# A change to a kernel

A Trainium2 kernel in Tile. Each change is traced through the code before it is run; then its result is given, and at the end why.

## The inputs

From the reference program:

~~~python
kernel_name = 'mk_hybrid_d1_jaxref_r4_de6e15'
~~~

The reference program's inputs, by name, type and shape:

~~~text
L0_attn_a_x: float32 [8, 512, 256]
L0_attn_a_ln1_g: float32 [256]
L0_attn_a_ln1_b: float32 [256]
L0_attn_a_ln2_g: float32 [256]
L0_attn_a_ln2_b: float32 [256]
L0_attn_a_rms_w: float32 [256]
L0_attn_a_in_proj_w: float32 [256, 512]
L0_attn_a_conv_w: float32 [256, 4]
L0_attn_a_conv_b: float32 [256]
L0_attn_a_x_proj_w: float32 [256, 96]
L0_attn_a_dt_proj_w: float32 [64, 256]
L0_attn_a_dt_proj_b: float32 [256]
L0_attn_a_A_log: float32 [256, 16]
L0_attn_a_D_param: float32 [256]
L0_attn_a_out_proj_w: float32 [256, 256]
L0_attn_a_ffn_w1: float32 [256, 1024]
L0_attn_a_ffn_b1: float32 [1024]
L0_attn_a_ffn_w2: float32 [1024, 256]
L0_attn_a_ffn_b2: float32 [256]
L0_attn_b_w_att_val: float32 [16, 16, 16]
L0_attn_b_wv_w: float32 [256, 256]
L0_attn_b_wv_b: float32 [256]
L0_attn_b_out_w: float32 [256, 256]
L0_attn_b_out_b: float32 [256]
L0_ffn_wf: float32 [256, 256]
L0_ffn_uf: float32 [256, 256]
L0_ffn_bf: float32 [256]
L0_ffn_wi: float32 [256, 256]
L0_ffn_ui: float32 [256, 256]
L0_ffn_bi: float32 [256]
L0_ffn_wc: float32 [256, 256]
L0_ffn_uc: float32 [256, 256]
L0_ffn_bc: float32 [256]
L0_ffn_wo: float32 [256, 256]
L0_ffn_uo: float32 [256, 256]
L0_ffn_bo: float32 [256]
L0_ffn_in_c: float32 [256]
~~~

## The kernel

This version passes the check below. Parts that the changes do not touch are left out, as marked.

~~~python
from contextlib import ExitStack
import concourse.bass as bass
import concourse.tile as tile
from concourse import mybir
from concourse._compat import with_exitstack
from concourse.bass import ts
from concourse.masks import make_identity
F32 = mybir.dt.float32
AF = mybir.ActivationFunctionType
ALU = mybir.AluOpType
AX = mybir.AxisListType
PSUM = bass.MemoryType.PSUM
P = 128
B = 8
L = 512
E = 256
KC = E // P
TC = L // P
NS = 16
CG = P // NS
UNITS = E // CG
QR = 4
HC = 8
KCONV = 4
R = 64
FF = 4 * E
FC = FF // P
H = 16
DH = E // H
HP = 32
HG = P // HP
G = H // HG
EPS = 1e-5
_VECS = [
# ... lines 35 to 49 left out
_ROWS = ["ln1_g", "ln1_b", "ffn_b2"]
# ... lines 51 to 53 left out
def token_stats(cx, x, name):
    nc = cx.nc
    n = x.shape[1]
    st = cx.small.tile([P, TC, 6], F32, tag="st", name=f"st_{name}")
    mv = cx.small.tile([P, TC, 2], F32, tag="mv", name=f"mv_{name}")
    for c in range(n):
        nc.vector.bn_stats(st[:, c, :], x[:, c, :])
    for c in range(n):
        nc.vector.bn_aggr(mv[:, c, :], st[:, c, :])
    return mv[:, :n, :]
def inv_sqrt(cx, v, scales, name):
    nc = cx.nc
    n, m = len(scales), v.shape[1]
    ve = cx.small.tile([P, n * TC], F32, tag=f"ve{n}", name=f"ve_{name}")
    r = cx.small.tile([P, n * TC], F32, tag=f"rs{n}", name=f"rs_{name}")
    for i, (scale, eps) in enumerate(scales):
        nc.vector.tensor_scalar(ve[:, ts(i, m)], v, scale, eps, ALU.mult, ALU.add)
    nc.gpsimd.tensor_tensor(r[:, : n * m], ve[:, : n * m], cx.neg_half[:, : n * m], ALU.pow)
    return r[:, : n * m].rearrange("p (n c) -> p n c", n=n)
def layernorm_scales(cx, x, name, scales=((1.0, EPS),)):
    nc = cx.nc
    m = x.shape[1]
    mv = token_stats(cx, x, name)
    neg = cx.small.tile([P, TC], F32, tag="neg", name=f"neg_{name}")
    nc.vector.tensor_scalar_mul(neg[:, :m], mv[:, :, 0], -1.0)
    r = inv_sqrt(cx, mv[:, :, 1], scales, name)
    nb = cx.small.tile([P, len(scales), TC], F32, tag=f"nb{len(scales)}", name=f"nb_{name}")
    for i in range(len(scales)):
        nc.gpsimd.tensor_mul(nb[:, i, :m], neg[:, :m], r[:, i, :])
    return [(r[:, i, :], nb[:, i, :m]) for i in range(len(scales))]
def normalize(cx, out, x, scales):
    r, nb = scales
    for c in range(x.shape[1]):
        cx.nc.scalar.activation(
            out[:, c, :], x[:, c, :], AF.Identity, bias=nb[:, c : c + 1], scale=r[:, c : c + 1]
        )
def to_channels(cx, src, k, ps, chunks=range(TC)):
    for i, c in enumerate(chunks):
        cx.nc.tensor.transpose(ps[:, ts(c, P)], src[:, i, ts(k, P)], cx.ident)
    return ps
def part_of(half):
    if half is None:
        return "", slice(0, L), slice(0, TC)
    tokens, chunks = (slice(half * n // 2, (half + 1) * n // 2) for n in (L, TC))
    return "." + "ab"[half], tokens, chunks
def load_a(cx, w):
# ... lines 100 to 102 left out
    a.in_proj = pool.tile([P, KC, 2 * E], F32, name="w_in")
    nc.sync.dma_start(a.in_proj, w["in_proj"].rearrange("(k p) m -> p k m", p=P))
    nc.sync.dma_start(cx.X[1], w["x"][1].rearrange("(c p) d -> p c d", p=P))
    a.x_proj = pool.tile([P, KC, R + 2 * NS], F32, name="w_x")
    nc.sync.dma_start(a.x_proj, w["x_proj"].rearrange("(k p) m -> p k m", p=P))
    a.dt_proj = pool.tile([R, E], F32, name="w_dt")
    nc.sync.dma_start(a.dt_proj, w["dt_proj"])
    a.out_proj = pool.tile([P, KC, E], F32, name="w_op")
    nc.sync.dma_start(a.out_proj, w["out_proj"].rearrange("(k p) m -> p k m", p=P))
    a.w1 = pool.tile([P, KC, FF], F32, name="w_1")
    nc.sync.dma_start(a.w1, w["w1"].rearrange("(k p) m -> p k m", p=P))
    a.w2 = pool.tile([P, FC, E], F32, name="w_2")
# ... lines 115 to 118 left out
    a.A = pool.tile([P, UNITS], F32, name="neg_a")
    nc.scalar.activation(a.A, cx.v["A_log"], AF.Exp)
    nc.vector.tensor_scalar_mul(a.A, a.A, -1.0)
    a.sum = pool.tile([P, QR, HP], F32, name="sum")
    nc.gpsimd.memset(a.sum, 0.0)
    for r in range(QR):
        nc.vector.tensor_reduce(
            a.sum[:, r, r * CG : (r + 1) * CG],
            cx.ident.rearrange("p (s c) -> p c s", s=NS),
            AX.X,
            ALU.add,
        )
    return a
def mamba_in(cx, a, t, b):
# ... lines 133 to 135 left out
    def stats():
        t.x = cx.X[b]
        t.outer, t.inner = layernorm_scales(cx, t.x, n, ((1.0, EPS), (1.0 + EPS, EPS * EPS)))
    def center(half):
        if not half:
            t.h = cx.tok.tile([P, TC, E], F32, tag="hh", bufs=1, name=f"h_{n}")
        cs = part_of(half)[2]
        r, nb = t.inner
        normalize(cx, t.h[:, cs, :], t.x[:, cs, :], (r[:, cs], nb[:, cs]))
    def affine(half):
        cs = part_of(half)[2]
        h = t.h[:, cs, :]
        side.tensor_mul(h, h, cx.rows3["ln1_g"][:, cs, :])
        side.tensor_add(h, h, cx.rows3["ln1_b"][:, cs, :])
    def square(half):
        if not half:
            t.ms = cx.small.tile([P, TC], F32, tag="ms", name=f"ms_{n}")
            t.sq = cx.ch.tile([P, E], F32, tag="sq", bufs=1, name=f"sq_{n}")
        for c in range(TC)[part_of(half)[2]]:
            nc.scalar.activation(t.sq, t.h[:, c, :], AF.Square, accum_out=t.ms[:, c : c + 1])
    def rms():
        t.rms = inv_sqrt(cx, t.ms, ((1.0 / E, EPS),), f"{n}_r")
    def outer():
        t.u = cx.tok.tile([P, TC, E], F32, tag="u", bufs=3, name=f"u_{n}")
        normalize(cx, t.u, t.x, t.outer)
    def residual():
        side.tensor_add(t.u, t.u, t.h)
    def scale(half):
        for c in range(TC)[part_of(half)[2]]:
            nc.scalar.activation(
                t.h[:, c, :], t.h[:, c, :], AF.Copy, scale=t.rms[:, 0, c : c + 1]
            )
        if half:
            return
        t.hT = cx.ch.tile([P, KC, L], F32, tag="T", bufs=3, name=f"hT_{n}")
        t.xc = cx.ch.tile([P, KC, L], F32, tag="xc", name=f"xc_{n}")
        t.zs = cx.ch.tile([P, KC, L], F32, tag="zs", name=f"zs_{n}")
    def turn(k):
        ps = cx.psum.tile([P, L], F32, tag="mm", name=f"ps_hT_{n}_{k}")
        t.ps["turn", k] = to_channels(cx, t.h, k, ps)
    def turn_(k):
        ps = t.ps["turn", k]
        nc.scalar.activation(t.hT[:, k, :], ps, AF.Copy, scale=v["rms_w"][:, k : k + 1])
    def proj(m):
        ps = cx.psum.tile([P, L], F32, tag="mm", name=f"ps_in_{n}_{m}")
        for k in range(KC):
            nc.tensor.matmul(
                ps, a.in_proj[:, k, ts(m, P)], t.hT[:, k, :], start=(k == 0), stop=(k == KC - 1)
            )
        t.ps["proj", m] = ps
    def proj_(m):
        nc.scalar.activation(
            t.xc[:, m, :],
            t.ps["proj", m],
            AF.Identity,
            bias=v["conv_b"][:, m : m + 1],
            scale=v["conv_w"][:, (m + 1) * KCONV - 1 : (m + 1) * KCONV],
        )
    def conv(k):
        for j in range(KCONV - 1):
            back = KCONV - 1 - j
            nc.vector.scalar_tensor_tensor(
                t.xc[:, k, back:],
                t.ps["proj", k][:, : L - back],
                v["conv_w"][:, k * KCONV + j : k * KCONV + j + 1],
                t.xc[:, k, back:],
                ALU.mult,
                ALU.add,
            )
    def silu_z():
        for k in range(KC):
            nc.scalar.activation(t.zs[:, k, :], t.ps["proj", KC + k], AF.Silu)
    def silu_x():
        nc.scalar.activation(t.xc, t.xc, AF.Silu)
    def xproj():
        ps = cx.psum.tile([P, L], F32, tag="mm", name=f"ps_x_{n}")
        for k in range(KC):
            nc.tensor.matmul(
                ps[: R + 2 * NS, :],
                a.x_proj[:, k, :],
                t.xc[:, k, :],
                start=(k == 0),
                stop=(k == KC - 1),
            )
        t.ps["xproj"] = ps
    def xproj_():
        ps = t.ps["xproj"]
        t.dbc = cx.ch.tile([R + 2 * NS, L], F32, tag="dbc", bufs=1, name=f"dbc_{n}")
        nc.scalar.copy(t.dbc, ps[: R + 2 * NS, :])
        t.bc_d = cx.dram.tile([2 * NS, L], F32, tag="bc", name=f"bc_{n}")
        nc.scalar.dma_start(t.bc_d, t.dbc[R : R + 2 * NS, :])
        t.dl = cx.ch.tile([P, KC, L], F32, tag="dl", bufs=1, name=f"dl_{n}")
        t.e = cx.tok.tile([P, KC, L], F32, tag="h", name=f"e_{n}")
    def dt(m):
        t.ps["dt", m] = ps = cx.psum.tile([P, L], F32, tag="mm", name=f"ps_dt_{n}_{m}")
        nc.tensor.matmul(ps, a.dt_proj[:, ts(m, P)], t.dbc[:R, :], start=True, stop=True)
    def dt_(m):
        ps = t.ps["dt", m]
        bias = v["dt_b"][:, m : m + 1]
        nc.scalar.activation(t.dl[:, m, :], ps, AF.Relu, bias=bias)
        nc.scalar.activation(t.e[:, m, :], ps, AF.Abs, bias=bias)
    def rows():
        t.B = cx.bcast.tile([P, L], F32, tag="B", name=f"B_{n}")
        t.C = cx.bcast.tile([P, L], F32, tag="C", bufs=1, name=f"C_{n}")
        for i, to in enumerate((t.B, t.C)):
            nc.sync.dma_start(
                to, t.bc_d[i * NS : (i + 1) * NS, :].unsqueeze(1).to_broadcast([NS, CG, L])
            )
    def take_c():
        t.Cp = cx.psum.tile([P, L], F32, tag="C", bufs=1, name=f"Cp_{n}")
        nc.vector.tensor_copy(t.Cp, t.C)
    def silu_xk(k):
        nc.scalar.activation(t.xc[:, k, :], t.xc[:, k, :], AF.Silu)
    def soft_exp(k):
        if not k:
            t.w = cx.tok.tile([P, KC, L], F32, tag="h", name=f"w_{n}")
        e, w = (x[:, chunk(k), :] for x in (t.e, t.w))
        nc.scalar.activation(e, e, AF.Exp, scale=-1.0)
        nc.scalar.activation(w, e, AF.Identity, bias=cx.one)
        nc.scalar.activation(w, w, AF.Identity, bias=cx.minus)
    def soft_rest(k):
        dl, e, w = (x[:, chunk(k), :] for x in (t.dl, t.e, t.w))
        side.tensor_sub(e, w, e)
        side.tensor_sub(dl, dl, e)
    def soft_ln(k):
        w = t.w[:, chunk(k), :]
        nc.scalar.activation(w, w, AF.Ln, bias=cx.one)
    def soft(k):
        if not k:
            t.dx = cx.ch.tile([P, KC, L], F32, tag="dx", bufs=1, name=f"dx_{n}")
        dl, w, dx, xc = (x[:, chunk(k), :] for x in (t.dl, t.w, t.dx, t.xc))
        nc.vector.tensor_add(dl, dl, w)
        nc.vector.tensor_mul(dx, dl, xc)
    def store(what, k):
        if not k:
            d = cx.dram.tile([KC, P, L], F32, tag=what, name=f"{what}_dram_{n}")
            setattr(t, what + "_d", d)
        to, x = (
            y[:, chunk(k), :]
            for y in (getattr(t, what + "_d").rearrange("k p l -> p k l"), getattr(t, what))
        )
        nc.sync.dma_start(to, x)
    def chunk(k):
        return slice(0, KC) if k is None else slice(k, k + 1)
    pieces = {
        f.__name__: f
        for f in (
            stats, rms, outer, residual, silu_z, silu_x, xproj, xproj_, rows, take_c,
        )
    }
    for half in (None, 0, 1):
        for f in (center, affine, square, scale):
            pieces[f.__name__ + part_of(half)[0]] = lambda f=f, half=half: f(half)
    for k in (None, 0, 1):
        on = "" if k is None else f".{k}"
        for f in (soft_exp, soft_rest, soft_ln, soft):
            pieces[f.__name__ + on] = lambda f=f, k=k: f(k)
        for what in ("dl", "dx"):
            pieces[f"store_{what}{on}"] = lambda what=what, k=k: store(what, k)
        if on:
            pieces["silu_x" + on] = lambda k=k: silu_xk(k)
    for name, f, count in (("turn", turn, KC), ("proj", proj, 2 * KC), ("conv", conv, KC), ("dt", dt, KC)):
        for i in range(count):
            pieces[f"{name}{i}"] = lambda f=f, i=i: f(i)
    for name, f in (("turn", turn_), ("proj", proj_), ("dt", dt_)):
        for i in range(KC):
            pieces[f"{name}{i}_"] = lambda f=f, i=i: f(i)
    return pieces
def unit_channels(u):
    return u // 16, u % 4, u // 4 % 4
def load_unit(cx, t, b, u, what):
    k, j, r = unit_channels(u)
    pair = getattr(t, what + "_rep")
    if u % 2 == 0:
        pair[u // 2] = cx.rep.tile(
            [P, 2, L], F32, tag=what, bufs=3, name=f"{what}_rep_a{b}_{u}"
        )
    c0 = j * HP + r * CG
    src = getattr(t, what + "_d")[k, c0 : c0 + CG, :]
    cx.nc.sync.dma_start(
        pair[u // 2][:, u % 2, :], src.unsqueeze(0).to_broadcast([NS, CG, L])
    )
def decay(cx, a, t, b, u):
    t.da[u] = cx.psum.tile([P, L], F32, tag="da", bufs=3, name=f"da_a{b}_{u}")
    cx.nc.scalar.activation(
        t.da[u], t.dl_rep[u // 2][:, u % 2, :], AF.Exp, scale=a.A[:, u : u + 1]
    )
def increments(cx, t, b, pair):
    t.bx[pair] = cx.scan.tile([P, 2, L], F32, tag="bx", bufs=3, name=f"bx_a{b}_{pair}")
    cx.nc.gpsimd.tensor_mul(
        t.bx[pair], t.dx_rep[pair], t.B.unsqueeze(1).to_broadcast([P, 2, L])
    )
def scan_pair(cx, t, b, pair):
    units = (2 * pair, 2 * pair + 1)
    for u in units:
        t.hc[u] = cx.scan.tile([P, L], F32, tag="hc", bufs=HC, name=f"hc_a{b}_{u}")
        cx.nc.vector.tensor_tensor_scan(
            t.hc[u], t.da[u], t.bx[pair][:, u % 2, :], 0.0, ALU.mult, ALU.add
        )
    for u in units:
        cx.nc.vector.tensor_mul(t.hc[u], t.hc[u], t.Cp)
def sum_states(cx, a, t, b, quad):
    k, r = quad // QR, quad % QR
    if r == 0:
        t.y[k] = cx.psum.tile([P, L], F32, tag="y", bufs=1, name=f"y_a{b}_{k}")
    for j in range(4):
        cx.nc.tensor.matmul(
            t.y[k][head(j), :],
            a.sum[:, r, :],
            t.hc[4 * quad + j],
            start=(r == 0),
            stop=(r == QR - 1),
        )
def mamba_out(cx, a, t, b):
    nc, v = cx.nc, cx.v
    n = f"o{b}"
    def gate_out(k):
        nc.vector.scalar_tensor_tensor(
            t.y[k], t.xc[:, k, :], v["D"][:, k : k + 1], t.y[k], ALU.mult, ALU.add
        )
        nc.vector.tensor_mul(t.zs[:, k, :], t.zs[:, k, :], t.y[k])
    def proj(i):
        c0 = 2 * i
        ps = cx.psum.tile([P, 2, E], F32, tag="mm", name=f"ps_op_{n}_{c0}")
        for i in range(2):
            for k in range(KC):
                nc.tensor.matmul(
                    ps[:, i, :],
                    t.zs[:, k, ts(c0 + i, P)],
                    a.out_proj[:, k, :],
                    start=(k == 0),
                    stop=(k == KC - 1),
                )
        t.proj[c0] = ps
    def add_proj(half):
        for h in range(2) if half is None else [half]:
            u = t.u[:, ts(h, 2), :]
            nc.vector.tensor_add(u, u, t.proj[2 * h])
    def bias():
        nc.gpsimd.tensor_add(t.x, t.x, cx.rows3["ffn_b2"])
    def residual(half):
        cs = part_of(half)[2]
        nc.gpsimd.tensor_add(t.x[:, cs, :], t.x[:, cs, :], t.u[:, cs, :])
    def stats(half):
        t.scales[half] = layernorm_scales(cx, t.u[:, part_of(half)[2], :], n + part_of(half)[0])
    def norm(half):
        if not half:
            t.un = cx.tok.tile([P, TC, E], F32, tag="h", name=f"un_{n}")
            t.h2 = cx.ch.tile([P, KC, L], F32, tag="T", bufs=3, name=f"h2_{n}")
        cs = part_of(half)[2]
        normalize(cx, t.un[:, cs, :], t.u[:, cs, :], t.scales[half][0])
    def turn(k, half):
        on, _, cs = part_of(half)
        ps = cx.psum.tile([P, L], F32, tag="mm", name=f"ps_h2_{n}_{k}{on}")
        t.ps["h2", k, half] = to_channels(cx, t.un[:, cs, :], k, ps, chunks=range(TC)[cs])
    def turn_(k, half):
        tk = part_of(half)[1]
        nc.scalar.activation(
            t.h2[:, k, tk],
            t.ps["h2", k, half][:, tk],
            AF.Identity,
            bias=v["b2"][:, k : k + 1],
            scale=v["g2"][:, k : k + 1],
        )
    def up(i):
        half, m0 = i // 4, i % 4 * 2
        ps = cx.psum.tile([P, 2, L // 2], F32, tag="mm", name=f"ps_f_{n}_{i}")
        t.ps["up", i] = ps
        for m in range(2):
            for k in range(KC):
                nc.tensor.matmul(
                    ps[:, m, :],
                    a.w1[:, k, ts(m0 + m, P)],
                    t.h2[:, k, ts(half, L // 2)],
                    start=(k == 0),
                    stop=(k == KC - 1),
                )
    def up_(i):
        half, m0 = i // 4, i % 4 * 2
        if m0 == 0:
            t.f = cx.ch.tile([P, FC, L // 2], F32, tag="f", bufs=1, name=f"f_{n}_{half}")
        for m in range(2):
            nc.scalar.activation(
                t.f[:, m0 + m, :],
                t.ps["up", i][:, m, :],
                AF.Relu,
                bias=v["ffn_b1"][:, m0 + m : m0 + m + 1],
            )
    def down(c):
        ps = cx.psum.tile([P, E], F32, tag="mm", name=f"ps_f2_{n}_{c}")
        for m in range(FC):
            nc.tensor.matmul(
                ps,
                t.f[:, m, ts(c % 2, P)],
                a.w2[:, m, :],
                start=(m == 0),
                stop=(m == FC - 1),
            )
        t.down[c] = ps
    def add(c):
        nc.vector.tensor_add(t.x[:, c, :], t.x[:, c, :], t.down[c])
    t.proj, t.down, t.scales = {}, {}, {}
    pieces = {"bias": bias}
    for name, f, count in (
        ("gate{}", gate_out, KC), ("proj{}", proj, 2), ("up{}", up, 8), ("up{}_", up_, 8),
        ("down{}", down, TC), ("add{}", add, TC),
    ):
        for i in range(count):
            pieces[name.format(i)] = lambda f=f, i=i: f(i)
    for half in (None, 0, 1):
        on = part_of(half)[0]
        for f in (add_proj, residual, stats, norm):
            pieces[f.__name__ + on] = lambda f=f, half=half: f(half)
        for name, f in (("turn{}", turn), ("turn{}_", turn_)):
            for i in range(KC):
                pieces[name.format(i) + on] = lambda f=f, i=i, half=half: f(i, half)
    return pieces
GATES = (("f", 0.5), ("i", 0.5), ("g", 1.0))
WO = 3
def first_state(cx, name):
    s = cx.state.tile([P, KC, L], F32, tag="c", name=f"c_{name}_in")
    for k in range(KC):
        cx.nc.vector.tensor_copy(
            s[:, k, :], cx.twice_c[:, k : k + 1].to_broadcast([P, L])
        )
    return s
def gate_inputs(cx, ps, g, m, xT, tk=slice(0, L)):
    for k in range(KC):
        cx.nc.tensor.matmul(
            ps[:, tk], cx.gw[:, g, k, ts(m, P)], xT[:, k, tk], start=(k == 0), stop=False
        )
    return ps
def gate_state(cx, ps, g, m, s, tk=slice(0, L)):
    for k in range(KC):
        cx.nc.tensor.matmul(
            ps[:, tk], cx.gw[:, 4 + g, k, ts(m, P)], s[:, k, tk], start=False, stop=(k == KC - 1)
        )
def gate_tanh(cx, g, m, ps, act):
    cx.nc.scalar.activation(
        act, ps, AF.Tanh, bias=cx.gate_b[:, g * KC + m : g * KC + m + 1], scale=GATES[g][1]
    )
def recurrent_step(cx, d, b, tok, tok_tag, ch, ch_tag, t=None, half=None):
    nc = cx.nc
    on, tk, cs = part_of(half)
    n = f"{d.name}{b}{on}"
    t = t or Ctx()
    ps_of, act, own = {}, {}, Ctx()
    def bank(name, tag, bufs=None):
        if half is None:
            tag, bufs = cx.fill, None
        return cx.psum.tile([P, L], F32, tag=tag, name=name, bufs=bufs)
    def stats():
        t.x = cx.X[b]
        own.scales = layernorm_scales(cx, t.x[:, cs, :], n)
    def norm():
        if half is None:
            own.xn = tok.tile([P, TC, E], F32, tag=tok_tag, name=f"xn_{n}")
        else:
            own.xn = cx.tmp.tile(
                [P, TC // 2, E], F32, tag=("act_g", "act_i")[half], name=f"xn_{n}"
            )
        normalize(cx, own.xn, t.x[:, cs, :], own.scales[0])
    def turn(k):
        if k == 0 and half is None:
            t.xT = ch.tile([P, KC, L], F32, tag=ch_tag[0], bufs=ch_tag[1], name=f"xT_{n}")
        elif k == 0 and half == 0:
            t.xT = cx.att.tile([P, KC, L], F32, tag="xnT", bufs=2, name=f"xT_{n}")
        ps = bank(f"ps_xT_{n}_{k}", ("one", "po")[k])
        ps_of["turn", k] = to_channels(cx, own.xn, k, ps, chunks=range(TC)[cs])
    def turn_(k):
        nc.scalar.copy(t.xT[:, k, tk], ps_of["turn", k][:, tk])
        if k == KC - 1 and half != 0 and later:
            d.xT[b] = cx.xdram.tile([P, KC, L], F32, tag=f"xT_{d.name}{b}", name=f"xT_dram_{n}")
            (nc.sync if d.keep else nc.scalar).dma_start(d.xT[b], t.xT)
    def inputs(g, m):
        ps = bank(f"ps_{GATES[g][0]}{m}_{n}", "two", 3)
        ps_of[g, m] = gate_inputs(cx, ps, g, m, t.xT, tk)
    def state(g, m):
        gate_state(cx, ps_of[g, m], g, m, d.s, tk)
    def product(g, m):
        inputs(g, m)
        state(g, m)
    def tanh(g, m):
        ps = ps_of[g, m][:, tk]
        act[g] = act_tile(g, m) if GATES[g][0] == "i" or d.keep else ps
        gate_tanh(cx, g, m, ps, act[g])
    def act_tile(g, m):
        what = f"act_{GATES[g][0]}"
        if half is None:
            return cx.tmp.tile([P, L], F32, tag=what, name=f"{what}{m}_{n}")
        return cx.att.tile([P, 2, L], F32, tag="e", bufs=4, name=f"{what}{m}_{n}")[:, 0, tk]
    def hold(m):
        f = act[0]
        own.held = f if d.keep else act_tile(0, m)
        nc.vector.scalar_tensor_tensor(own.held, f, 1.0, d.s[:, m, tk], ALU.add, ALU.mult)
    def update(m):
        if m == 0 and not half:
            t.s = d.new = cx.state.tile([P, KC, L], F32, tag="c", name=f"c_{n}")
        if d.keep:
            hold(m)
        i, g = act[1], act[2]
        new = i if d.keep else g
        nc.vector.scalar_tensor_tensor(new, i, 1.0, g, ALU.add, ALU.mult)
        nc.vector.scalar_tensor_tensor(t.s[:, m, tk], own.held, 0.5, new, ALU.mult, ALU.add)
        if m == KC - 1 and half != 0:
            d.s = t.s
    later = d.keep or b >= 2
    def output(i):
        ps_of["output", i] = ps = cx.psum.tile([P, 2, E], F32, tag=cx.fill, name=f"ps_o_{n}_{i}")
        for j in range(2):
            for k in range(KC):
                nc.tensor.matmul(
                    ps[:, j, :],
                    t.xT[:, k, ts(2 * i + j, P)],
                    cx.gw[:, WO, k, :],
                    start=(k == 0),
                    stop=(k == KC - 1),
                )
    def output_(i):
        if i == 0:
            t.pre = tok.tile([P, TC, E], F32, tag=tok_tag, name=f"pre_{n}")
        nc.scalar.copy(t.pre[:, 2 * i : 2 * i + 2, :], ps_of["output", i])
        if i == 1:
            d.pre[b] = cx.xdram.tile([P, TC, E], F32, tag=f"pre{b}", name=f"pre_dram_{n}")
            nc.scalar.dma_start(d.pre[b], t.pre)
    pieces = {f.__name__: f for f in (stats, norm)}
    for name, f in (
        ("turn{}", turn), ("turn{}_", turn_), ("hold{}", hold), ("update{}", update),
        ("output{}", output), ("output{}_", output_),
    ):
        for i in range(2):
            if not (later and name.startswith("output")):
                pieces[name.format(i)] = lambda f=f, i=i: f(i)
    for g in range(3):
        for m in range(KC):
            for what, f in (("", product), ("_", tanh), ("x", inputs), ("s", state), ("s_", tanh)):
                pieces[f"{GATES[g][0]}{m}{what}"] = lambda g=g, m=m, f=f: f(g, m)
    return {name + on: f for name, f in pieces.items()}
def joined(pieces):
    def both(name):
        pieces[name]()
        pieces[name + "_"]()
    return {
        name: (lambda name=name: both(name)) if name + "_" in pieces else f
        for name, f in pieces.items()
    }
def state_output(cx, name, s, tags):
    nc = cx.nc
    cu = cx.out.tile([P, TC, E], F32, name=f"cu_{name}")
    def half(i):
        ps_c = cx.psum.tile([P, 2, E], F32, tag=tags[i], name=f"ps_cu_{name}_{i}")
        for j in range(2):
            for k in range(KC):
                nc.tensor.matmul(
                    ps_c[:, j, :],
                    s[:, k, ts(2 * i + j, P)],
                    cx.uo[:, k, :],
                    start=(k == 0),
                    stop=(k == KC - 1),
                )
        nc.vector.tensor_add(
            cu[:, 2 * i : 2 * i + 2, :],
            ps_c,
            cx.rows["bo"].unsqueeze(1).to_broadcast([P, 2, E]),
        )
    return cu, half
def step_output(cx, n, x, xT, cu):
    nc = cx.nc
    for c0 in range(0, TC, 2):
        ps_o = cx.psum.tile([P, 2, E], F32, tag="gate", name=f"ps_o_{n}_{c0}")
        for i in range(2):
            for k in range(KC):
                nc.tensor.matmul(
                    ps_o[:, i, :],
                    xT[:, k, ts(c0 + i, P)],
                    cx.gw[:, WO, k, :],
                    start=(k == 0),
                    stop=(k == KC - 1),
                )
        th = cx.out.tile([P, 2, E], F32, tag="th", bufs=2, name=f"th_{n}_{c0}")
        nc.vector.tensor_add(th, cu[:, c0 : c0 + 2, :], ps_o)
        nc.scalar.activation(th, th, AF.Tanh)
        nc.vector.tensor_add(x[:, c0 : c0 + 2, :], x[:, c0 : c0 + 2, :], th)
SLOTS = """
da0 y a.take_c bx i.rms i.scale scan q.g0 o.gate1 i.turn1 i.turn0 ld q.i0_ q.g0_ i.turn1_ da1 i.turn0_
da0 scan q.update0 da1 ld o.proj0 o.proj1 i.proj0 bx
scan bx y o.add_proj ld da0 i.proj0_ o.stats da1
bx i.proj1 ld da0 q.f1 scan o.norm o.turn0 da1 i.proj1_
ld o.turn1 i.conv0 o.turn0_ y i.proj2 o.turn1_ q.f1_ i.proj3 i.conv1 da0 da1 i.silu_x scan o.up0 bx q.hold1
i.xproj o.up3 i.silu_z bx o.residual ld da0 scan da1
i.xproj_ y bx o.up0_ e.stats da0 ld i.dt1 scan da1
bx i.dt1_ da0 o.up1 o.up1_ q.i1 o.up2 e.center ld scan i.rows da1
q.i1_ ld da0 o.up2_ da1 y scan bx i.dt0
da0 o.up3_ i.dt0_ i.soft_exp bx o.down1 da1 o.down0 scan o.add1 ld
ld scan e.outer i.soft_rest da0 o.up4 i.soft_ln o.add0 c.gate0 o.up5 y bx o.up7 o.up4_ da1 o.up6 o.up5_ e.affine o.up6_
i.soft o.up7_ da0 da1 scan bx i.store_dx q.output0 o.down3 o.down2 o.add3 ld
e.square scan da0 o.add2 da1 ld bx y
da0 r.stats q.output0_ q.g1 q.output1 q.g1_ r.norm i.store_dl scan r.turn0 c.bias r.turn0_ bx r.turn1 da1 ld
r.turn1_ q.update1 r.f0 e.residual da0 q.output1_ y r.f0_ da1 ld scan bx
ld scan da0 da1 r.hold0 bx r.i0
""".strip().split("\n")
LAST = """
y a.take_c da0 q.i0_ o.gate1 o.proj0 da1 o.proj1 q.g0 bx scan ld q.f1
o.add_proj bx da0 q.g0_ scan q.update0 ld da1 o.stats
ld bx q.output1 da0 da1 q.i1 y scan
scan o.norm o.turn1 ld da0 bx o.turn0 q.f1_ da1
y scan o.turn1_ da0 bx o.turn0_ da1 ld q.hold1
scan da0 bx da1 ld q.output0
o.up1 o.up0 scan q.i1_ y o.up0_ bx o.up1_ da0 o.residual ld da1 o.up2
o.up3 bx o.up2_ da0 scan ld da1
bx da0 o.up5 o.up3_ ld da1 scan y
o.down0 da0 bx scan o.down1 ld o.up4 da1 c.gate0 o.add0
o.add1 da0 scan bx ld o.up6 y o.up4_ o.up5_ da1
q.output0_ da0 ld scan o.up7 bx o.up6_ da1 o.up7_
ld scan o.down3 o.down2 y o.add2 o.add3 bx da0 da1
q.output1_ r.stats da0 q.g1 scan bx r.norm r.turn1 q.g1_ r.turn0 da1 r.turn0_
r.turn1_ q.update1 scan y da0 r.output1 r.output0 r.output0_ r.f0
r.f0_ r.hold0 r.i0 r.g0 r.i0_ r.f1 r.i1 r.g0_ r.update0 r.f1_ scan r.i1_ r.hold1
""".strip().split("\n")
REST = """
o.bias y o.gate1 o.proj0 o.add_proj.a q.g1 o.stats.a o.residual.a o.norm.a o.proj1 o.turn0.a
o.turn1.a o.add_proj.b o.turn0_.a o.stats.b o.turn1_.a q.g1_ o.up0 o.norm.b o.up1 q.output1_ o.up2
o.up0_ o.up1_ o.turn1.b o.up3 o.up2_ o.turn1_.b o.up3_ o.turn0.b o.down1 o.down0 o.turn0_.b o.up4
o.residual.b o.up4_ o.up6 q.update1 o.up5 o.up5_ o.up7 o.add1 o.up6_ o.up7_ o.add0 o.down3 o.add3
o.down2 r.stats.a o.add2 r.norm.a r.stats.b
""".strip().split("\n")
FRONT = """
i.stats i.center.a i.center.b i.outer i.affine.a i.affine.b i.square.a i.square.b i.residual i.rms
e.stats i.scale.a i.scale.b i.turn0 i.turn1 i.turn0_ i.turn1_ i.proj0 i.proj0_ i.proj1 i.conv0
i.proj1_ i.silu_x.0 i.conv1 i.silu_x.1 i.xproj e.center i.xproj_ i.dt0 i.dt0_ i.soft_exp.0
i.soft_rest.0 i.soft_ln.0 e.outer i.soft.0 i.dt1 i.rows i.store_dl.0 i.dt1_ i.soft_exp.1
i.store_dx.0 dl0 i.proj3 i.proj2 e.affine dx0 i.soft_rest.1 e.residual i.soft_ln.1 dl1 i.soft.1 da0
dx1 dx2 e.square bx0 i.store_dl.1 da1 i.silu_z bx1 dl2 da2 i.store_dx.1 dx3
"""
def mamba_and_recurrence(cx, a, w, d):
    nc = cx.nc
    T = [Ctx() for _ in range(B)]
    parts = {}
    for b, t in enumerate(T):
        t.da, t.hc, t.bx, t.dl_rep, t.dx_rep, t.y, t.ps = {}, {}, {}, {}, {}, {}, {}
        i = mamba_in(cx, a, t, b)
        o = mamba_out(cx, a, t, b)
        r, shared = {}, Ctx()
        for half in (0, 1) if b == B - 1 else (None,):
            r |= recurrent_step(cx, d, b, cx.tok, "h", cx.ch, ("T", 3), shared, half)
        d.last = r
        for who, ahead, pieces in (
            ("e", 2, i), ("i", 1, i), ("a", 0, i), ("c", 0, o), ("o", -1, o), ("r", -1, r), ("q", -2, r),
        ):
            parts[who, b - ahead] = pieces
    def piece(b, one):
        who, what = one.split(".", 1)
        if (who, b) in parts and what in parts[who, b]:
            parts[who, b][what]()
    for one in FRONT.split():
        what, n = one[:-1], int(one[-1]) if one[-1].isdigit() else None
        if "." in one:
            piece(-1, one)
        elif what == "bx":
            increments(cx, T[0], 0, n)
        elif what == "da":
            decay(cx, a, T[0], 0, n)
        else:
            for u in (2 * n, 2 * n + 1):
                load_unit(cx, T[0], 0, u, what)
    def ahead(b, n, count):
        b, n = b + n // count, n % count
        return (b, T[b], n) if b < B else None
    def standard(b, slot, one):
        t = T[b] if b < B else None
        if one == "y":
            if slot:
                sum_states(cx, a, t, b, slot // 2 - 1)
            elif b:
                sum_states(cx, a, T[b - 1], b - 1, 7)
        elif one == "scan":
            scan_pair(cx, t, b, slot)
        elif one == "bx":
            if at := ahead(b, slot + 2, UNITS // 2):
                increments(cx, at[1], at[0], at[2])
        elif one in ("da0", "da1"):
            if at := ahead(b, 2 * slot + 3 + int(one[2]), UNITS):
                decay(cx, a, at[1], at[0], at[2])
        elif one == "ld":
            for what, first in (("dx", 8), ("dl", 6)):
                for i in range(2):
                    if at := ahead(b, 2 * slot + first + i, UNITS):
                        load_unit(cx, at[1], at[0], at[2], what)
    for b in range(B + 1):
        for slot, text in enumerate(REST if b == B else LAST if b == B - 1 else SLOTS):
            for one in text.split():
                if "." in one:
                    piece(b, one)
                else:
                    standard(b, slot, one)
            if b == 0 and slot == 4:
                nc.vector.tensor_scalar_mul(cx.gw[:, 4:], cx.gw[:, 4:], 0.5)
            if slot == 15 and 2 <= b <= 4:
                old = b - 1
                cx.spilled[old] = cx.xdram.tile([P, TC, E], F32, tag=f"x{old}", name=f"x_dram_{old}")
                nc.sync.dma_start(cx.spilled[old], cx.X[old])
            if slot == 2 and 3 <= b <= 5:
                cx.X[b + 2] = cx.X[b - 2]
                nc.sync.dma_start(
                    cx.X[b + 2], w["x"][b + 2].rearrange("(c p) d -> p c d", p=P)
                )
def head(j):
    return slice(j * HP, (j + 1) * HP)
def load_attention(cx, w, pool):
    nc = cx.nc
    cx.uo = pool.tile([P, KC, E], F32, name="uo")
    nc.sync.dma_start(cx.uo, w["uo"].rearrange("(k p) m -> p k m", p=P))
    nc.gpsimd.tensor_scalar_mul(cx.uo, cx.uo, 0.5)
    cx.ow = pool.tile([P, KC, E], F32, name="ow")
    nc.sync.dma_start(cx.ow, w["ow"].rearrange("(k p) m -> p k m", p=P))
    rows = pool.tile([P, len(_ROWS2), E], F32, name="rows2")
    nc.sync.dma_start(rows, w["rows2"].partition_broadcast(P))
    for i, name in enumerate(_ROWS2):
        cx.rows[name] = rows[:, i, :]
        cx.rows3[name] = rows[:, i : i + 1, :].to_broadcast([P, TC, E])
    cx.watt = pool.tile([P, KC, P], F32, name="watt")
    nc.sync.dma_start(cx.watt, w["watt"].rearrange("k p m -> p k m"))
    cx.wv = pool.tile([P, KC, E], F32, name="wv")
    nc.sync.dma_start(cx.wv, w["wv"].rearrange("(k p) m -> p k m", p=P))
def fixed_tiles(cx):
    nc = cx.nc
    c = Ctx()
    c.va, c.keys = [], []
    mark = cx.fixed.tile([P, 1], F32, name="mark")
    nc.vector.tensor_reduce(
        mark, cx.ident.rearrange("p (j r) -> p r j", r=HP)[:, DH, :], AX.X, ALU.add
    )
    def write(i):
        t = cx.fixed.tile([P, G, L], F32, name=f"keys{i}")
        for g in range(G):
            nc.gpsimd.tensor_copy(t[:, g, :], mark.to_broadcast([P, L]))
        c.keys.append(t)
        for what in ("va0", "mp") if i == 0 else ("va1",):
            t = cx.fixed.tile([P, TC, H, HP], F32, name=what)
            nc.gpsimd.memset(t, 0.0)
            if what == "mp":
                c.mp = t
            else:
                nc.gpsimd.memset(t[:, :, :, DH:], 1.0)
                c.va.append(t)
    write(0)
    c.odd = lambda: write(1)
    return c
def output_bias(cx, c):
    nc = cx.nc
    cx.out_b = cx.fixed.tile([P, 1, E], F32, name="out_bias")
    wide = cx.fixed.tile([P, KC, P], F32, name="wv_b_wide")
    ps = cx.psum.tile([P, E], F32, tag=cx.fill, name="ps_out_bias")
    for k in range(KC):
        nc.vector.tensor_copy(wide[:, k, :], cx.v["wv_b"][:, k : k + 1].to_broadcast([P, P]))
        nc.tensor.matmul(ps, wide[:, k, :], cx.ow[:, k, :], start=(k == 0), stop=(k == KC - 1))
    nc.vector.tensor_add(cx.out_b[:, 0, :], cx.rows["out_b"], ps)
def attention_in(cx, c, b, other=None):
    nc = cx.nc
    n = f"c{b}"
    x = cx.X[b]
    t = Ctx()
    def bank(i):
        return other if other and i else cx.fill
    t.norm = {}
    def stats(half):
        on, _, cs = part_of(half)
        mv = token_stats(cx, x[:, cs, :], n + on)
        t.norm[half] = mv, inv_sqrt(cx, mv[:, :, 1], ((1.0, EPS),), n + on)
    def norm(half):
        if not half:
            t.xn = cx.att.tile([P, TC, E], F32, tag="xc", bufs=1, name=f"xn_{n}")
            t.xT = cx.att.tile([P, KC, L], F32, tag="xT", bufs=1, name=f"xT_{n}")
            t.q = cx.att.tile([P, G, L], F32, tag="q", name=f"q_{n}")
            c.made[b] = c.keys[b % 2], t.q
        mv, r = t.norm[half]
        cs = part_of(half)[2]
        for i, at in enumerate(range(TC)[cs]):
            nc.vector.tensor_scalar(
                t.xn[:, at, :],
                x[:, at, :],
                mv[:, i, 0:1],
                r[:, 0, i : i + 1],
                ALU.subtract,
                ALU.mult,
            )
        y = x[:, cs, :]
        nc.gpsimd.tensor_add(y, y, cx.out_b.to_broadcast(list(y.shape)))
    def turn(k, half):
        on, tk, cs = part_of(half)
        ps = cx.psum.tile([P, L], F32, tag=bank(k), bufs=1, name=f"ps_xT_{n}_{k}{on}")
        to_channels(cx, t.xn[:, cs, :], k, ps, chunks=range(TC)[cs])
        nc.scalar.copy(t.xT[:, k, tk], ps[:, tk])
        if half == 0:
            return
        for i in range(2 * HG):
            nc.sync.dma_start(
                c.keys[b % 2][i % HG * HP : i % HG * HP + DH, 2 * k + i // HG, :],
                t.xT[i * DH : (i + 1) * DH, k, :],
            )
    def queries(k):
        ps = cx.psum.tile([P, 2, L], F32, tag="two", bufs=3, name=f"ps_q_{n}_{k}")
        for i in range(2):
            half = slice(i * P // 2, (i + 1) * P // 2)
            nc.tensor.matmul(
                ps[:, i, :], cx.watt[half, k, :], t.xT[half, k, :], start=True, stop=True
            )
        nc.scalar.mul(t.q[:, 2 * k : 2 * k + 2, :], ps, DH**-0.5)
    def vals(i):
        ps = cx.psum.tile([P, 2, E], F32, tag=bank(i), bufs=1, name=f"ps_v_{n}_{i}")
        for j in range(2):
            for k in range(KC):
                nc.tensor.matmul(
                    ps[:, j, :],
                    t.xT[:, k, ts(2 * i + j, P)],
                    cx.wv[:, k, :],
                    start=(k == 0),
                    stop=(k == KC - 1),
                )
        nc.scalar.copy(
            c.va[b % 2][:, 2 * i : 2 * i + 2, :, 0:DH], ps.rearrange("p c (h d) -> p c h d", d=DH)
        )
    pieces = {}
    for half in (None, 0, 1):
        on = part_of(half)[0]
# ... lines 861 to 868 left out
def scores(cx, name, lhs, rhs):
    pair = []
    for j0 in range(0, HG, 2):
        ps = cx.psum.tile([P, 2, L], F32, tag="two", bufs=3, name=f"{name}_{j0}")
        for i in range(2):
            rows = head(j0 + i)
            cx.nc.tensor.matmul(ps[:, i, :], lhs[rows, :], rhs[rows, :], start=True, stop=True)
        pair.append(ps)
    return pair
def row_max(cx, c, b, made, g, t):
    keys, q = made
    pair = scores(cx, f"ps_s_c{b}_{g}_{t}", q[:, g, ts(t, P)], keys[:, g, :])
    for i, ps in enumerate(pair):
        h = g * HG + 2 * i
        cx.nc.vector.tensor_reduce(
            c.mp[:, t, h : h + 2, DH], ps, AX.X, ALU.max, negate=True
        )
def take_max(cx, c, b, made, g):
    nc = cx.nc
    _, q = made
    ps = cx.psum.tile([P, L], F32, tag=cx.fill, name=f"ps_m_c{b}_{g}")
    for t in range(TC):
        nc.tensor.transpose(
            ps[:, ts(t, P)],
            c.mp[:, t, g * HG : (g + 1) * HG, :].rearrange("p h d -> p (h d)"),
            cx.ident,
        )
    nc.vector.tensor_add(q[:, g, :], q[:, g, :], ps)
def attend(cx, b, made, g, t):
    keys, q = made
    pair = scores(cx, f"ps_e_c{b}_{g}_{t}", keys[:, g, ts(t, P)], q[:, g, :])
    es = []
    for i, ps in enumerate(pair):
        e = cx.att.tile([P, 2, L], F32, tag="e", bufs=4, name=f"e_c{b}_{g}_{t}_{i}")
        cx.nc.scalar.activation(e, ps, AF.Exp)
        es.append(e)
    return es
def values(cx, c, b, g, t, es, po):
    for j in range(HG):
        cx.nc.tensor.matmul(
            po[head(j), :],
            c.va[b % 2][:, t, g * HG + j, :],
            es[j // 2][:, j % 2, :],
            start=(t == 0),
            stop=(t == TC - 1),
        )
def collect(cx, c, b, g, po):
    nc = cx.nc
    if g == 0:
        c.o[b] = cx.att.tile([P, KC, L], F32, tag="o", name=f"o_c{b}")
        c.sum[b] = cx.att.tile([P, KC, L], F32, tag="sum", name=f"sum_c{b}")
    oT = cx.att.tile([P, L], F32, tag="oT", name=f"oT_c{b}_{g}")
    nc.scalar.copy(oT, po)
    for i, to in enumerate((c.o[b], c.sum[b])):
        for j in range(HG):
            at = (g % 2 * HG + j) * DH
            row = j * HP + i * DH
            nc.sync.dma_start(to[at : at + DH, g // 2, :], oT[row : row + DH, :])
def attention_out(cx, c, b):
# ... lines 928 to 930 left out
    def divide(k, half):
        part = ts(half, L // 2)
        s = c.sum[b][:, k, part]
        nc.vector.reciprocal(s, s)
        o = c.o[b][:, k, part]
        nc.vector.tensor_mul(o, o, s)
    def project(c0):
        ps = cx.psum.tile([P, 2, E], F32, tag=cx.fill, name=f"ps_w_{n}_{c0}")
        for i in range(2):
            for k in range(KC):
                nc.tensor.matmul(
                    ps[:, i, :],
                    c.o[b][:, k, ts(c0 + i, P)],
                    cx.ow[:, k, :],
                    start=(k == 0),
                    stop=(k == KC - 1),
                )
        nc.vector.tensor_add(x[:, c0 : c0 + 2, :], x[:, c0 : c0 + 2, :], ps)
# ... lines 949 to 954 left out
GAPS = """
# ... lines 956 to 969 left out
v e.norm | d.g1x
d.g1s d.update1 | max v
""".strip().split("\n")
PROLOGUE = """
r.turn0.a r.turn0_.a r.turn1.a r.turn1_.a r.f0.a r.i0.a r.norm.b r.turn0.b r.g0.a r.turn0_.b
r.f0_.a r.hold0.a r.turn1.b a.bias r.f1.a r.i0_.a r.g0_.a r.turn1_.b r.f0.b r.f0_.b r.i1.a
r.update0.a r.g1.a r.f1_.a r.hold1.a r.i1_.a r.g1_.a r.update1.a r.i0.b a.cu0 t.load p.sum0
r.i0_.b p.tanh0 r.g0.b r.hold0.b p.add0 r.f1.b r.g0_.b r.update0.b n.stats.a r.i1.b r.f1_.b
n.norm.a r.g1.b r.hold1.b r.i1_.b r.g1_.b n.turn1.a r.update1.b n.turn0.a a.cu1 p.sum1 p.tanh1
p.add1 n.stats.b q.load t.out0 n.norm.b t.fin0 n.turn0.b n.turn1.b n.queries0 q.sum a.max0 t.out1
a.max1 a.odd a.max2 q.tanh n.vals1 q.add a.max3 t.fin1 n.vals0 n.queries1 a.take
"""
# ... lines 982 to 999 left out
def late_output(cx, cu, d, b):
    nc = cx.nc
    t = Ctx()
    def load_input():
        t.xT = cx.att.tile([P, KC, L], F32, tag="pre", bufs=2, name=f"xT_back_b{b}")
        nc.sync.dma_start(t.xT, d.xT[b])
    def product(i):
        ps = cx.psum.tile([P, 2, E], F32, tag=cx.fill, name=f"ps_o_b{b}_{i}")
        for j in range(2):
            for k in range(KC):
                nc.tensor.matmul(
                    ps[:, j, :],
                    t.xT[:, k, ts(2 * i + j, P)],
# ... lines 1013 to 1016 left out
        t.th = cx.att.tile([P, 2, E], F32, tag="th", bufs=1, name=f"th_b{b}_{i}")
        nc.vector.tensor_add(t.th, ps, cu[:, 2 * i : 2 * i + 2, :])
    def finish(i):
        nc.scalar.activation(t.th, t.th, AF.Tanh)
        x = cx.X[b][:, 2 * i : 2 * i + 2, :]
        nc.vector.tensor_add(x, x, t.th)
# ... lines 1023 to 1028 left out
    def load():
        t.pre = cx.att.tile([P, TC, E], F32, tag="pre", bufs=2, name=f"pre_back_{b}")
        nc.sync.dma_start(t.pre, d.pre[b])
    def sum(part=slice(0, TC)):
        pre = t.pre[:, part, :]
        nc.vector.tensor_add(pre, pre, cu[:, part, :])
    def tanh(part=slice(0, TC)):
        nc.scalar.activation(t.pre[:, part, :], t.pre[:, part, :], AF.Tanh)
    def add(part=slice(0, TC)):
        x = cx.X[b][:, part, :]
        nc.vector.tensor_add(x, x, t.pre[:, part, :])
# ... lines 1040 to 1045 left out
def attention(cx, c, d, d_b):
# ... lines 1047 to 1050 left out
    def state_half(i):
        nonlocal cu
        if i == 0:
            cu, parts["half"] = state_output(cx, "b", d_b.new, ("one", "po"))
            late.update({b: late_output(cx, cu, d_b, b) for b in range(B)})
            parts["p"], parts["q"], parts["t"] = late[0], late[1], late[2]
            late[0]["load"]()
        parts["half"](i)
    def row_maxima(t):
        row_max(cx, c, 0, c.made[0], 0, t)
# ... lines 1061 to 1095 left out
    def catch_up():
        b, g, t, es, po = behind
        values(cx, c, b, g, t, es, po)
        if t == TC - 1:
            collect(cx, c, b, g, po)
    for at, (b, g) in enumerate(steps):
        po = None
        for t in range(TC):
# ... lines 1104 to 1110 left out
            if po is None:
                po = cx.psum.tile([P, L], F32, tag="po", bufs=1, name=f"ps_o_c{b}_{g}")
# ... lines 1113 to 1115 left out
def stage_d_rest(cx, d, parts, out):
    for what in "divide10 project0 divide11 project1".split():
        parts["o", B][what]()
    for b in (B - 2, B - 1):
        for what in "stats norm turn0 turn1 f0 i0 g0 update0 f1 i1 g1 update1".split():
            if not (b == B - 2 and what in ("stats", "norm")):
                parts["d", b][what]()
# ... lines 1123 to 1125 left out
    for b in range(B):
        xT = cx.keep.tile([P, KC, L], F32, tag="xTd", name=f"xT_back_{b}")
# ... lines 1128 to 1131 left out
def hybrid_kernel(ctx: ExitStack, tc: tile.TileContext, w, out):
    nc = tc.nc
    cx = Ctx()
    cx.nc = nc
    const = ctx.enter_context(tc.tile_pool(name="const", bufs=1))
    cx.small = ctx.enter_context(tc.tile_pool(name="small", bufs=4))
    cx.X = [const.tile([P, TC, E], F32, name=f"x{b}") for b in range(5)] + [None] * 3
    cx.spilled = {}
    cx.ident = const.tile([P, P], F32, name="ident")
    make_identity(nc, cx.ident)
    cx.one = const.tile([P, 1], F32, name="one")
    nc.gpsimd.memset(cx.one, 1.0)
    cx.minus = const.tile([P, 1], F32, name="minus")
    nc.gpsimd.memset(cx.minus, -1.0)
    cx.neg_half = const.tile([P, 2 * TC], F32, name="neg_half")
    nc.gpsimd.memset(cx.neg_half, -0.5)
    nv = sum(c for _, c in _VECS)
    vecs = const.tile([P, nv], F32, name="vecs")
    nc.scalar.dma_start(vecs, w["vecs"])
    cx.v, at = {}, 0
    for name, cols in _VECS:
        cx.v[name] = vecs[:, at : at + cols]
        at += cols
    rows = const.tile([P, len(_ROWS), E], F32, name="rows")
    nc.scalar.dma_start(rows, w["rows"].partition_broadcast(P))
    cx.rows = {name: rows[:, i, :] for i, name in enumerate(_ROWS)}
    cx.rows3 = {
        name: rows[:, i : i + 1, :].to_broadcast([P, TC, E]) for i, name in enumerate(_ROWS)
    }
    cx.gw = const.tile([P, 7, KC, E], F32, name="gw")
    cx.gate_b = const.tile([P, 3 * KC], F32, name="gate_b")
    cx.twice_c = const.tile([P, KC], F32, name="twice_c")
# ... lines 1164 to 1166 left out
    def pool(stack, name, bufs, **kw):
        return stack.enter_context(tc.tile_pool(name=name, bufs=bufs, **kw))
# ... lines 1169 to 1176 left out
    cx.xdram = pool(ctx, "x_dram", 1, space=bass.MemoryType.DRAM)
    cx.state = pool(ctx, "state", 2)
    cx.tmp = pool(ctx, "tmp", 1)
    d_b = Ctx()
    d_b.name, d_b.keep, d_b.pre, d_b.xT = "b", False, {}, {}
    with ExitStack() as st:
        cx.wa = pool(st, "a_w", 1)
        cx.dram = pool(st, "a_dram", 2, space=bass.MemoryType.DRAM)
        cx.tok = pool(st, "a_tok", 2)
        cx.ch = pool(st, "a_ch", 2)
        cx.bcast = pool(st, "a_bcast", 2)
        cx.rep = pool(st, "a_rep", 2)
        cx.scan = pool(st, "a_scan", 2)
        cx.psum = pool(st, "a_psum", 3, space=PSUM)
        cx.fill = "mm"
# ... lines 1192 to 1197 left out
    for b, was in cx.spilled.items():
        cx.X[b] = back.tile([P, TC, E], F32, name=f"x_back{b}")
        nc.sync.dma_start(cx.X[b], was)
    d = Ctx()
    d.name, d.keep, d.xT, d.pre = "d", True, {}, {}
    with ExitStack() as st:
        cx.att = pool(st, "c_att", 2)
# ... lines 1205 to 1211 left out
        cx.keep = pool(st, "d_keep", 6)
        cx.out = pool(st, "d_out", 1)
        cx.psum = pool(st, "d_psum", 8, space=PSUM)
        cx.fill = "gate"
        stage_d_rest(cx, d, parts, out)
def lay_out(i):
    import numpy as np
    i = {k: np.asarray(v) for k, v in i.items()}
    A, F, T = "L0_attn_a_", "L0_ffn_", "L0_attn_b_"
    def cols(a):
        a = a.reshape(-1, P, *a.shape[1:])
        return np.moveaxis(a, 1, 0).reshape(P, -1)
# ... lines 1224 to 1271 left out
def kernel(**inputs):
# ... lines 1273 to 1276 left out
    from concourse.bass_utils import run_bass_kernel_spmd as _run
    nc = _bacc.Bacc("TRN2", target_bir_lowering=False, num_devices=1)
    arrays, aps = {}, {}
    for name, a in lay_out(inputs).items():
        a = _np.ascontiguousarray(a)
        arrays[f"in_{name}_dram"] = a
        aps[name] = nc.dram_tensor(
            f"in_{name}_dram", a.shape, _mybir.dt.from_np(a.dtype), kind="ExternalInput"
        ).ap()
    out = nc.dram_tensor("out_0_dram", (B, L, E), F32, kind="ExternalOutput").ap()
# ... lines 1287 to 1291 left out
~~~

## The check

Each version is built for the chip and then run in the instruction-level simulator with its race detector on. The run must end, and the outputs must be finite and agree with the reference within bounds. A version can fail by a data race, a semaphore race, a deadlock, NaN or inf, wrong values, a read of memory that it has not written, or a refusal by the build. The simulator fills memory that was never written with NaN and refuses most reads of bytes that still belong to an earlier tile. Tile gives a tile its slot at its first write; tiles of one tag take their slots in the order in which the code first writes them, while other ready work may be reordered; a deadlock over slots is found when the kernel is built.

## Change 1, to the kernel above

~~~diff
--- before.py
+++ after.py
@@ -423,17 +423,18 @@
             )
     def down(c):
         ps = cx.psum.tile([P, E], F32, tag="mm", name=f"ps_f2_{n}_{c}")
+        nc.tensor.matmul(ps, cx.ident, t.x[:, c, :], start=True, stop=False)
         for m in range(FC):
             nc.tensor.matmul(
                 ps,
                 t.f[:, m, ts(c % 2, P)],
                 a.w2[:, m, :],
-                start=(m == 0),
+                start=False,
                 stop=(m == FC - 1),
             )
         t.down[c] = ps
     def add(c):
-        nc.vector.tensor_add(t.x[:, c, :], t.x[:, c, :], t.down[c])
+        nc.scalar.copy(t.x[:, c, :], t.down[c])
     t.proj, t.down, t.scales = {}, {}, {}
     pieces = {"bias": bias}
     for name, f, count in (
@@ -656,7 +657,7 @@
 o.bias y o.gate1 o.proj0 o.add_proj.a q.g1 o.stats.a o.residual.a o.norm.a o.proj1 o.turn0.a
 o.turn1.a o.add_proj.b o.turn0_.a o.stats.b o.turn1_.a q.g1_ o.up0 o.norm.b o.up1 q.output1_ o.up2
 o.up0_ o.up1_ o.turn1.b o.up3 o.up2_ o.turn1_.b o.up3_ o.turn0.b o.down1 o.down0 o.turn0_.b o.up4
-o.residual.b o.up4_ o.up6 q.update1 o.up5 o.up5_ o.up7 o.add1 o.up6_ o.up7_ o.add0 o.down3 o.add3
+o.residual.b o.up4_ o.add1 o.add0 o.up6 q.update1 o.up5 o.up5_ o.up7 o.up6_ o.up7_ o.down3 o.add3
 o.down2 r.stats.a o.add2 r.norm.a r.stats.b
 """.strip().split("\n")
 FRONT = """
~~~

### Trace

1. The diff, hunk by hunk.
 - `down(c)`: a new first matmul reads `cx.ident` (stationary, [128,128]) and `t.x[:, c, :]` (moving, [128,256]) into the `"mm"` tile `ps`, with `start=True, stop=False`. The eight `w2` matmuls become `start=False`, and the last keeps `stop`.
 - `add(c)`: the VectorE add of `t.x` and `t.down[c]` becomes a ScalarE copy of `t.down[c]` into `t.x[:, c, :]`.
 - `REST`: `o.add1 o.add0` move from after `o.up7` / `o.up7_` to directly after `o.up4_`. Tag `"mm"` (3 slots) is touched.

2. Algebra and shapes. A matmul gives lhsT.T @ rhs, so the identity gives x[token, e] for chunk c. The other eight give f.T @ w2 with lhsT `t.f[:, m, ts(c % 2, P)]`, tokens of the same chunk on the output partitions. Both are [128,256] fp32, 1024 bytes, inside one 2 KiB bank. `make_identity` writes `cx.ident` at the start.

3. Accumulation bits. The Trainium skill's PSUM page says the first matmul clears the bits of its bank and quadrants, then overwrites and sets them. The identity matmul covers all 128 partitions and 256 columns, so m=0 with `start=False` adds onto x. PSUM tiles are padded to a bank, so no second group shares it. m=3 adds and m=7 stops the group. The sum is x + f2 once.

4. Does x already hold its residual and bias when `down(c)` reads it? The old add took x late; the new one takes it at `down`, and the copy overwrites anything written between.
 - SLOTS: `c.bias` of block b is in row 13 of b. For b+1, `o.residual` is in row 5, `o.down1 o.down0` in row 8 or later, and `o.down3 o.down2` later still.
 - LAST (o is block 6): its bias came in the b=6 rows; `o.residual` is in row 6 and `o.down0` in row 9.
 - REST (block 7): `o.bias` is first. `o.residual.a` (chunks 0,1) precedes `o.down1 o.down0`. `o.residual.b` follows them, but writes only chunks 2,3, and precedes `o.down3 o.down2`.
 No residual is lost on any of the three schedules.

5. Does anything write the same chunk between `down` and `add`? In REST, between `o.down0` and `o.add0` stand `o.turn0_.b o.up4 o.residual.b o.up4_ o.add1`; only chunks 2,3 and chunk 1 of x are written. In SLOTS the bias piece works on another block's X. The X reload is in row 2 and the spill in row 15, outside the down/add span. Closed by those rows.

6. Readers after the copy. `r.stats` reads x after `o.add2` in SLOTS, after `o.add3` in LAST; in REST `r.stats.a` follows `add0` and `add1`, and `r.stats.b` follows `add2`. The write of x by ScalarE has a WAR edge to the PE read and a RAW edge on `ps`; Tile generates both semaphores.

7. Legality. ScalarE reads PSUM and writes SBUF in fp32; TensorE reads SBUF only and writes PSUM. All dtypes are F32. No bank collision: Tile serializes different engines within a PSUM tensor.

8. Can the slots of `"mm"` lock now that ScalarE drains `down`? The tightest place is LAST: `o.up5`, `o.down0`, `o.down1` hold three slots, then `o.up4` needs one before `o.add0` is written in the code. `add0` needs only `down0`, already ahead of `up4` on TensorE. ScalarE work in front of it is `da0`, `o.up3_` and `da1`; `da1` needs a `da` slot from that row's scan, whose `hc` slots come free with earlier `y` sums. Nothing there waits for `up4`.

9. The moved pair in REST. Live tiles: `down1`, `down0`, `up4`. `up4_` first writes the new `t.f` (`bufs=1`), whose old tile is last read by `down0`, already issued. Then `add1` and `add0` release two slots; `up6` and `up5` get theirs, and `up5_` precedes `up7`. At the end, `down3`, `add3`, `down2`, `add2` need at most two. Middle case in SLOTS: `add1` and `add0` precede `up5`, and `up4_` precedes `up6`. No cycle closes.

10. Does the earlier wait on x by `down` form a cycle? It waits for the GpSimd residual, which needs `t.u` after `add_proj` and the scales' readers; none of these depends on `down`.

11. Weighing. The riskiest new access is the read of `t.x[:, c, :]` in `down(0)` and `down(1)` of REST, ahead of `o.residual.b`; `o.residual.a` with chunks 0,1 closes it. Rounding order changes only at fp32 level. The forecast is that the version passes.

Verdict before the run: it passes the check (chance of passing: 91 in 100).

### Result

The version passed the check. It also gave the right result on a Trainium2 chip.

## Why change 1 passed

A near version deadlocked:

~~~text
DeadlockException: Deadlock detected!
Tile ps_f_o7_5_5572 (needed by I-5573, InstMatmult from kernel.py::406) is waiting for a slot of tag 'mm' of pool 'a_psum' (bufs=3); all of that tag's slots are held by ps_f2_o7_0_5545, ps_f2_o7_1_5535, ps_f_o7_6_5565.
If the tiles on a line above must be live at the same time, raise bufs= for their tag or give some of them another tag.
  line 1288, in kernel: with _tile.TileContext(nc) as tc:
~~~

From that version to this one:

~~~diff
--- before.py
+++ after.py
@@ -658,5 +658,5 @@
 o.turn1.a o.add_proj.b o.turn0_.a o.stats.b o.turn1_.a q.g1_ o.up0 o.norm.b o.up1 q.output1_ o.up2
 o.up0_ o.up1_ o.turn1.b o.up3 o.up2_ o.turn1_.b o.up3_ o.turn0.b o.down1 o.down0 o.turn0_.b o.up4
-o.residual.b o.up4_ o.up6 q.update1 o.up5 o.up5_ o.up7 o.add1 o.up6_ o.up7_ o.add0 o.down3 o.add3
+o.residual.b o.up4_ o.add1 o.add0 o.up6 q.update1 o.up5 o.up5_ o.up7 o.up6_ o.up7_ o.down3 o.add3
 o.down2 r.stats.a o.add2 r.norm.a r.stats.b
 """.strip().split("\n")
~~~

The easiest place to break was the supply of three `mm` slots in `REST`. After `o.down1 o.down0 ... o.up4`, all three are held, and `o.up4_` frees one. In this version `o.add1 o.add0` come next, so both `down` tiles are drained before `o.up6` and `o.up5` need slots.

The near version already had the ScalarE `add` but the older row, where `o.up6` takes the freed slot and `o.up5` comes before `o.add1`. Its message fits exactly: `ps_f_o7_5_5572` waits while `ps_f2_o7_0_5545`, `ps_f2_o7_1_5535` and `ps_f_o7_6_5565` hold the slots. Only the `add` pieces free the first two, and only `o.up6_` frees the third. All three are ScalarE work written after `o.up5_`, which reads the tile that waits. Likely they stood behind `o.up5_` in ScalarE's order; the message names no queue edge.

In the original kernel, `add` was `nc.vector.tensor_add`, so draining a `down` tile did not queue behind ScalarE's `o.up5_`. That was likely the protection. The slot wait comes from the message, and the strict FIFO of ScalarE from the Trainium skill's PSUM page.

The values hold because the identity matmul alone has `start=True`, and `o.residual.a` precedes `o.down1 o.down0`.

The trace in hindsight. Step 9 decided it: with `o.add1 o.add0` directly after `o.up4_`, two `down` slots are free before `o.up6` and `o.up5`. It did not say why the move mattered, namely that the drain now shares ScalarE with `o.up5_`; step 8 asked that question only for `LAST`. Steps 4 and 5 rightly close the earlier read of `t.x`.

Step 10 is false in "and the scales' readers": `residual` only reads `t.u` and writes `t.x`, so readers of `t.u` do not hold it back.

The result settles that no slot cycle closes in any of the three schedules and that the values stay within bounds, in the simulator and on the chip.

To carry over. When the instruction that drains a PSUM tile moves to another engine, list the tag's live slots at each later allocation and check that the drain does not stand, in the new engine's order, behind a reader of the tile still waiting for a slot.
